# Kernel start-up: packed attention weight loads, the first batch's layernorm divided between VectorE and GpSimd, and a finer-grained hand-off of the q/k parts

A Trainium2 kernel in raw Bass, reviewed for correctness before it was run.

## The reference

~~~python
import numpy as np
import jax
import jax.numpy as jnp
def _softmax(x, axis=-1):
    return jax.nn.softmax(x, axis=axis)
def _gelu(x):
    return jax.nn.gelu(x, approximate=True)
def _silu(x):
    return jax.nn.silu(x)
def _sigmoid(x):
    return jax.nn.sigmoid(x)
def _layernorm(x, axis=-1, eps=1e-05):
    m = jnp.mean(x, axis=axis, keepdims=True)
    v = jnp.var(x, axis=axis, keepdims=True)
    return (x - m) / jnp.sqrt(v + eps)
def _scatter_add(tgt, idx, src, axis=0):
    return tgt.at[idx].add(src)
def _segment_sum(src, seg, n):
    return jax.ops.segment_sum(src, seg, n)
kernel_name = 'mk_sandwich_d1_jaxref_r8_6a41fa'
def setup_inputs(seed: int=0):
    np.random.seed(seed)
    _w = jnp.asarray
    def _L0_attn_setup():
        import jax, jax.numpy as jnp
        import numpy as np
        D_MODEL = 128
        NUM_HEADS = 16
        D_K = D_MODEL // NUM_HEADS
        key = jax.random.key(seed)
        ks = jax.random.split(key, 9)
        B, T = (2, 256)
        s = 1.0 / np.sqrt(D_MODEL)
        return {'x': jax.random.normal(ks[0], (B, T, D_MODEL), dtype=jnp.float32), 'w_q': jax.random.normal(ks[1], (D_MODEL, D_MODEL), dtype=jnp.float32) * s, 'b_q': jnp.zeros((D_MODEL,), dtype=jnp.float32), 'w_k': jax.random.normal(ks[2], (D_MODEL, D_MODEL), dtype=jnp.float32) * s, 'b_k': jnp.zeros((D_MODEL,), dtype=jnp.float32), 'w_v': jax.random.normal(ks[3], (D_MODEL, D_MODEL), dtype=jnp.float32) * s, 'b_v': jnp.zeros((D_MODEL,), dtype=jnp.float32), 'w_o': jax.random.normal(ks[4], (D_MODEL, D_MODEL), dtype=jnp.float32) * s, 'b_o': jnp.zeros((D_MODEL,), dtype=jnp.float32)}
    _L0_attn_in = _L0_attn_setup()
    def _L0_ffn_setup():
        import jax, jax.numpy as jnp
        import numpy as np
        HIDDEN = 128
        MOE_INTER = 64
        SHARED_INTER = 256
        N_EXPERTS = 32
        TOP_K = 6
        N_GROUP = 8
        TOPK_GROUP = 4
        ROUTED_SCALE = 2.5
        def _relu2(x):
            return jnp.square(jax.nn.relu(x))
        def _router(x, gate_w, e_bias):
            T = x.shape[0]
            logits = x.astype(jnp.float32) @ gate_w.astype(jnp.float32).T
            scores = jax.nn.sigmoid(logits)
            sc = scores + e_bias[None, :]
            g = sc.reshape(T, N_GROUP, N_EXPERTS // N_GROUP)
            group_scores = jax.lax.top_k(g, 2)[0].sum(-1)
            group_idx = jax.lax.top_k(group_scores, TOPK_GROUP)[1]
            group_mask = jnp.zeros_like(group_scores).at[jnp.arange(T)[:, None], group_idx].set(1.0)
            score_mask = jnp.repeat(group_mask, N_EXPERTS // N_GROUP, axis=1)
            masked = jnp.where(score_mask > 0, sc, 0.0)
            topk_idx = jax.lax.stop_gradient(jax.lax.top_k(masked, TOP_K)[1])
            topk_w = jnp.take_along_axis(scores, topk_idx, axis=1)
            topk_w = topk_w / (topk_w.sum(-1, keepdims=True) + 1e-20)
            topk_w = topk_w * ROUTED_SCALE
            return (topk_idx, topk_w)
        if __name__ == '__main__':
            out = reference(**setup_inputs())
            print(out.shape, out.dtype)
        key = jax.random.key(seed)
        ks = jax.random.split(key, 6)
        s = 0.02
        return {'hidden_states': jax.random.normal(ks[0], (2, 128, HIDDEN), jnp.float32), 'gate_w': jax.random.normal(ks[1], (N_EXPERTS, HIDDEN), jnp.float32) * s, 'e_bias': jnp.zeros((N_EXPERTS,), jnp.float32), 'up_w': jax.random.normal(ks[2], (N_EXPERTS, MOE_INTER, HIDDEN), jnp.float32) * s, 'down_w': jax.random.normal(ks[3], (N_EXPERTS, HIDDEN, MOE_INTER), jnp.float32) * s, 'shared_up_w': jax.random.normal(ks[4], (SHARED_INTER, HIDDEN), jnp.float32) * s, 'shared_down_w': jax.random.normal(ks[5], (HIDDEN, SHARED_INTER), jnp.float32) * s}
    _L0_ffn_in = _L0_ffn_setup()
    _d = {'L0_attn_x': _L0_attn_in['x'], 'L0_attn_w_q': _L0_attn_in['w_q'], 'L0_attn_b_q': _L0_attn_in['b_q'], 'L0_attn_w_k': _L0_attn_in['w_k'], 'L0_attn_b_k': _L0_attn_in['b_k'], 'L0_attn_w_v': _L0_attn_in['w_v'], 'L0_attn_b_v': _L0_attn_in['b_v'], 'L0_attn_w_o': _L0_attn_in['w_o'], 'L0_attn_b_o': _L0_attn_in['b_o'], 'L0_ffn_gate_w': _L0_ffn_in['gate_w'], 'L0_ffn_e_bias': _L0_ffn_in['e_bias'], 'L0_ffn_up_w': _L0_ffn_in['up_w'], 'L0_ffn_down_w': _L0_ffn_in['down_w'], 'L0_ffn_shared_up_w': _L0_ffn_in['shared_up_w'], 'L0_ffn_shared_down_w': _L0_ffn_in['shared_down_w']}
    _x0 = _d['L0_attn_x']
    _d['L0_attn_x'] = jax.random.normal(jax.random.fold_in(jax.random.key(seed), 1), (16, 256, 128), dtype=_x0.dtype)
    del _x0
    return _d
def reference(L0_attn_x, L0_attn_w_q, L0_attn_b_q, L0_attn_w_k, L0_attn_b_k, L0_attn_w_v, L0_attn_b_v, L0_attn_w_o, L0_attn_b_o, L0_ffn_gate_w, L0_ffn_e_bias, L0_ffn_up_w, L0_ffn_down_w, L0_ffn_shared_up_w, L0_ffn_shared_down_w):
    def _L0_attn_ref(x, w_q, b_q, w_k, b_k, w_v, b_v, w_o, b_o):
        import jax, jax.numpy as jnp
        import numpy as np
        D_MODEL = 128
        NUM_HEADS = 16
        D_K = D_MODEL // NUM_HEADS
        B, T, D = x.shape
        H, dk = (NUM_HEADS, D_K)
        def proj(w, b):
            y = jnp.einsum('btd,ed->bte', x, w) + b
            return y.reshape(B, T, H, dk).transpose(0, 2, 1, 3)
        q = proj(w_q, b_q)
        k = proj(w_k, b_k)
        v = proj(w_v, b_v)
        scores = jnp.einsum('bhtd,bhsd->bhts', q, k) / jnp.sqrt(jnp.float32(dk))
        attn = jax.nn.softmax(scores, axis=-1)
        out = jnp.einsum('bhts,bhsd->bhtd', attn, v)
        out = out.transpose(0, 2, 1, 3).reshape(B, T, D)
        return jnp.einsum('btd,ed->bte', out, w_o) + b_o
    def _L0_ffn_ref(hidden_states, gate_w, e_bias, up_w, down_w, shared_up_w, shared_down_w):
        import jax, jax.numpy as jnp
        import numpy as np
        HIDDEN = 128
        MOE_INTER = 64
        SHARED_INTER = 256
        N_EXPERTS = 32
        TOP_K = 6
        N_GROUP = 8
        TOPK_GROUP = 4
        ROUTED_SCALE = 2.5
        def _relu2(x):
            return jnp.square(jax.nn.relu(x))
        def _router(x, gate_w, e_bias):
            T = x.shape[0]
            logits = x.astype(jnp.float32) @ gate_w.astype(jnp.float32).T
            scores = jax.nn.sigmoid(logits)
            sc = scores + e_bias[None, :]
            g = sc.reshape(T, N_GROUP, N_EXPERTS // N_GROUP)
            group_scores = jax.lax.top_k(g, 2)[0].sum(-1)
            group_idx = jax.lax.top_k(group_scores, TOPK_GROUP)[1]
            group_mask = jnp.zeros_like(group_scores).at[jnp.arange(T)[:, None], group_idx].set(1.0)
            score_mask = jnp.repeat(group_mask, N_EXPERTS // N_GROUP, axis=1)
            masked = jnp.where(score_mask > 0, sc, 0.0)
            topk_idx = jax.lax.stop_gradient(jax.lax.top_k(masked, TOP_K)[1])
            topk_w = jnp.take_along_axis(scores, topk_idx, axis=1)
            topk_w = topk_w / (topk_w.sum(-1, keepdims=True) + 1e-20)
            topk_w = topk_w * ROUTED_SCALE
            return (topk_idx, topk_w)
        if __name__ == '__main__':
            out = reference(**setup_inputs())
            print(out.shape, out.dtype)
        B, S, H = hidden_states.shape
        x = hidden_states.reshape(-1, H)
        T = x.shape[0]
        topk_idx, topk_w = _router(x, gate_w, e_bias)
        combine = jnp.zeros((T, N_EXPERTS), topk_w.dtype).at[jnp.arange(T)[:, None], topk_idx].add(topk_w)
        h = _relu2(jnp.einsum('th,eih->tei', x, up_w))
        h = h * combine[:, :, None]
        moe_out = jnp.einsum('tei,ehi->th', h, down_w)
        shared = _relu2(x @ shared_up_w.T) @ shared_down_w.T
        return (moe_out + shared).reshape(B, S, H)
    x = L0_attn_x
    x = x + _layernorm(_L0_attn_ref(_layernorm(x, axis=-1), L0_attn_w_q, L0_attn_b_q, L0_attn_w_k, L0_attn_b_k, L0_attn_w_v, L0_attn_b_v, L0_attn_w_o, L0_attn_b_o), axis=-1)
    x = x + _layernorm(_L0_ffn_ref(_layernorm(x, axis=-1), L0_ffn_gate_w, L0_ffn_e_bias, L0_ffn_up_w, L0_ffn_down_w, L0_ffn_shared_up_w, L0_ffn_shared_down_w), axis=-1)
    return x
_drawn_inputs = setup_inputs
def setup_inputs(seed=0):
    import zlib
    import numpy as np
    out = dict(_drawn_inputs(seed))
    spreads = {'L0_attn_b_q': (0.0, 0.1),
     'L0_attn_b_k': (0.0, 0.1),
     'L0_attn_b_v': (0.0, 0.1),
     'L0_attn_b_o': (0.0, 0.1),
     'L0_ffn_e_bias': (0.0, 0.1)}
    factors = {}
    for name, (base, spread) in spreads.items():
        noise = np.random.default_rng([zlib.crc32(name.encode()), seed]).standard_normal(out[name].shape)
        drawn = base * np.exp(spread * noise) if base else spread * noise
        out[name] = jnp.asarray(drawn.astype(out[name].dtype))
    for name, factor in factors.items():
        out[name] = (out[name] * factor).astype(out[name].dtype)
    return out
~~~

## The kernel before

This version passed the check below.

Parts that the change does not touch are left out, as marked.

~~~python
from contextlib import ExitStack
import numpy as np
import concourse.bass as bass
from concourse import mybir
F32 = mybir.dt.float32
BF16 = mybir.dt.bfloat16
F32R = mybir.dt.float32r
I32 = mybir.dt.int32
ALU = mybir.AluOpType
ACT = mybir.ActivationFunctionType
AX = mybir.AxisListType
P = 128
NB, T, D = 16, 256, 128
H, DK = 16, 8
TH = T // P
NT = NB * TH
NBLK = H // 2
UB = NBLK // 2
NU = 2 * NB
SLOTS = 6
Q_PARTS = (0, 0, 0, 1, 1, 2)
K_PARTS = (0, 1, 2, 0, 1, 0)
QK_ROWS = SLOTS * DK
M_ROWS = 3
DIFF_ROWS = QK_ROWS + M_ROWS
HALF = P // 2
RING = 6
XSLOT = 2
LEAD = 3
S1_RING, S2_RING = 3, 2
SCALE = float(DK) ** -0.5
KEY_HEADS = (1, 0)
VC = 32
E, EI, GROUPS, TOPG, TOPK = 32, 64, 8, 4, 6
ROUTED_SCALE = 2.5
SI = 256
TILE = 512
NTILE = NB * T // TILE
C4 = TILE // P
RBLK = E * EI // P
SBLK = SI // P
FBLK = RBLK + SBLK
HRING = URING = 4
CGROUP, CRING = 2, 4
NGROUP = RBLK // CGROUP
ROOT_SCALE = ROUTED_SCALE ** 0.5
AHEAD = 4
FIRST = TH * AHEAD
ROUTE_AT = ((3, 4, 5, 6, 7, 8, 9, 11),
            (0, 1, 2, 3, 4, 5, 6, 8))
SPREAD_AT = (13, 11)
NORM_Y_AT = ((3, 4, 5, 6), (1, 3, 4, 5))
NORM_X1_AT = ((12, 13, 14, 15), (11, 12, 13, 14))
ROUTE_FIRST = {(NB - 3, 12): 0, (NB - 3, 14): 1, (NB - 2, 1): 2, (NB - 2, 4): 3, (NB - 2, 8): 4, (NB - 2, 9): 5,
               (NB - 2, 10): 6, (NB - 2, 12): 7}
PREP = (5, 8)
NORM_S = (1, 4, 7, 8)
LAG = 3
HIGH_MASK = -(1 << 12)
CUT = TILE // P
NCUT = -(-FBLK // CUT)
CUT_BATCH = 4
EPS = 1e-5
RSQRT_MAGIC = 0x5F3759DF
ONE_TWICE = float(np.array([0x3F803F80], np.uint32).view(np.float32)[0])
LN_LINKS = 5
RT_LINKS = 16
ABSENT, TAKEN = -3.0e38, 3.0e38
class Link:
    def __init__(self, eng, sem, base):
        self.eng, self.sem, self.base, self.n = eng, sem, base, 0
    def __call__(self, instruction):
        self.n += 1
        instruction.then_inc(self.sem, 1)
        self.eng.wait_ge(self.sem, self.base + self.n)
def block_kernel(nc, x, wq, wk, wv, wo, bq, bk, bv, bo, gate, ebias, up, shup, down, shdown,
                 ident_f, ident_b, out):
    with ExitStack() as ctx:
        def sb(name, shape, dt=F32):
            return ctx.enter_context(nc.sbuf_tensor(name, shape, dt))
        def ps(name, shape):
            return ctx.enter_context(nc.psum_tensor(name, shape, F32))
        def sem(name):
            return ctx.enter_context(nc.semaphore(name))
        q_scratch = nc.dram_tensor("q_scratch", (NB, SLOTS, 4, DK, UB, T), BF16).ap()
        k_scratch = nc.dram_tensor("k_scratch", (NB, SLOTS, 4, DK, UB, T), BF16).ap()
        c_scratch = nc.dram_tensor("c_scratch", (NTILE, NGROUP, 2, CGROUP, TILE), F32).ap()
        xbig = sb("xbig", [P, NT, D])
        ybig = sb("ybig", [P, NT, D])
        wq_sb, wk_sb = sb("wq_sb", [P, D]), sb("wk_sb", [P, D])
        wv_sb, wo_sb = sb("wv_sb", [P, D]), sb("wo_sb", [P, D])
        bqk_sb = sb("bqk_sb", [P, 2])
        bv_sb, bo_sb = sb("bv_sb", [P, D]), sb("bo_sb", [P, D])
        gate_sb = sb("gate_sb", [P, E])
        ebias_sb = sb("ebias_sb", [P, C4, E])
        up_hi, up_lo = sb("up_hi", [P, FBLK, P], F32R), sb("up_lo", [P, FBLK, P], F32R)
        down_sb = sb("down_sb", [P, FBLK, D])
        idf, idb = sb("idf", [P, P]), sb("idb", [P, P], BF16)
        stats, stats2, stats3, stats4 = (sb(n, [P, c, 6]) for n, c in (
            ("stats", NT), ("stats2", C4), ("stats3", C4), ("stats4", C4)))
        rs1, nm1 = sb("rs1", [P, NT]), sb("nm1", [P, NT])
        rs2, nm2 = sb("rs2", [P, C4]), sb("nm2", [P, C4])
        rs3, nm3 = sb("rs3", [P, C4]), sb("nm3", [P, C4])
        rs4, nm4 = sb("rs4", [P, C4]), sb("nm4", [P, C4])
        nw_v, nw_t, nw_m, nw_d, nw_h = (sb(f"nw_{n}", [P, NT]) for n in "vtmdh")
        work2, work3, work4 = ([sb(f"work{k}_{n}", [P, C4]) for n in "vtmdh"] for k in (2, 3, 4))
        tiny = sb("tiny", [P, 2])
        power = sb("power", [P, NT])
        xn = sb("xn", [P, TH, D])
        xnT = [sb(f"xnT{i}", [P, T]) for i in range(3)]
        q_parts = [sb(f"q_parts{i}", [P, 3, T], BF16) for i in range(2)]
        k_parts = [sb(f"k_parts{i}", [P, 3, T], BF16) for i in range(2)]
        q_rest, k_rest = sb("q_rest", [P, T]), sb("k_rest", [P, T])
        qp = [sb(f"qp{i}", [P, UB, T], BF16) for i in range(RING)]
        kp = [sb(f"kp{i}", [P, UB, T], BF16) for i in range(RING)]
# ... lines 116 to 135 left out
        G_ALL, E_ALL = GROUPS + 8 - TOPG, E + 8 - TOPK
# ... lines 137 to 156 left out
        pX, pY = ps("pX", [P, TILE]), ps("pY", [P, TILE])
        pXb = pX[:, :].bitcast(BF16)
        pU = [pS1[i][:, :] for i in range(2)] + [pS2[i][:, :, :].rearrange("p a b -> p (a b)") for i in range(2)]
        pF = [pS1[2][:, :], pY[:, :]]
        pN = pO[:, :, :].rearrange("p a b -> p (a b)")
        xq_loaded = [sem(f"xq_loaded{i}") for i in range(3)]
        wqk_loaded = sem("wqk_loaded")
        wa_loaded = sem("wa_loaded")
        wb_loaded = sem("wb_loaded")
        tiny_set = sem("tiny_set")
        preset = sem("preset")
        ones_set = sem("ones_set")
        ln1_done = sem("ln1_done")
        ln1_stats = sem("ln1_stats")
        ln1_rest_done = sem("ln1_rest_done")
        ln1_rest_link = sem("ln1_rest_link")
        ln1_link = sem("ln1_link")
        xn_done = sem("xn_done")
        xnT_done = sem("xnT_done")
        xnT_kept = sem("xnT_kept")
        qk_done = sem("qk_done")
        part1_done = sem("part1_done")
        rest_done = sem("rest_done")
        part2_done = sem("part2_done")
        part3_done = sem("part3_done")
        scratch_done = [sem(f"scratch_done{i}") for i in range(2)]
        packed = [sem(f"packed{i}") for i in range(RING)]
# ... lines 184 to 230 left out
        rect_done = sem("rect_done")
        sq_done = sem("sq_done")
        down_done = sem("down_done")
        fT_kept = sem("fT_kept")
        f_done = sem("f_done")
        ln4_done = sem("ln4_done")
        fn_done = sem("fn_done")
        var4_done, root4_done = sem("var4_done"), sem("root4_done")
        ln4_last = sem("ln4_last")
        ot_done = sem("ot_done")
        ot_last = sem("ot_last")
        stored = [sem(f"stored{i}") for i in range(2)]
        N_WQK, N_WA, N_WB = 5, 5, 9
        N_PARTS = 16 * 6
        Y_ALL = NB
        block = ctx.enter_context(nc.Block())
        def x1_bank(i):
            return pX[:, :] if i < 2 else pF[(i - 1) % 2]
        def part3(eng, wait, b):
            wait(part2_done, b + 1)
            eng.tensor_tensor(q_parts[b % 2][:, 2], q_rest[:, :], q_parts[b % 2][:, 1], ALU.subtract)
            eng.tensor_tensor(k_parts[b % 2][:, 2], k_rest[:, :], k_parts[b % 2][:, 1],
                              ALU.subtract).then_inc(part3_done, 1)
        def norm_chain(eng, wait, link, st, work, rs, nm, before_write=None, fused=False):
            v, t, m, d, half = work
            even, odd = st[:, :, 0:3], st[:, :, 3:6]
            eng.tensor_tensor(d, even[:, :, 1], odd[:, :, 1], ALU.subtract)
            eng.tensor_tensor(m, even[:, :, 1], odd[:, :, 1], ALU.add)
            link(eng.tensor_tensor(v, even[:, :, 2], odd[:, :, 2], ALU.add))
            eng.tensor_tensor(d, d, d, ALU.mult)
            eng.tensor_scalar(m, m, -0.5, None, ALU.mult)
            link(eng.tensor_scalar(v, v, 1.0 / D, EPS, ALU.mult, ALU.add))
            link(eng.tensor_scalar(d, d, 0.25, None, ALU.mult))
            link(eng.tensor_tensor(v, v, d, ALU.add))
            if before_write:
                wait(*before_write)
            if not fused:
                link(eng.tensor_tensor(rs, v, power[:, 0:v.shape[-1]], ALU.pow))
                return eng.tensor_tensor(nm, m, rs, ALU.mult)
            eng.tensor_scalar(half, v, -0.5, None, ALU.mult)
            link(eng.tensor_scalar(rs.bitcast(I32), v.bitcast(I32), -0.5, float(RSQRT_MAGIC), ALU.mult, ALU.add))
            for _ in range(3):
                link(eng.tensor_tensor(t, rs, rs, ALU.mult))
                link(eng.tensor_tensor(t, t, half, ALU.mult))
                link(eng.scalar_tensor_tensor(out=rs, in0=t, scalar=1.5, in1=rs, op0=ALU.add, op1=ALU.mult))
            return eng.tensor_tensor(nm, m, rs, ALU.mult)
        @block.sync
        def _(sp):
            xd = x.rearrange("(n p) d -> p n d", p=P)
            sp.dma_start(xbig[:, 0:TH], xd[:, 0:TH]).then_inc(xq_loaded[0], 16)
            sp.dma_start(idf[:, :], ident_f).then_inc(wqk_loaded, 16)
            sp.dma_start(wq_sb[:, :], wq).then_inc(wqk_loaded, 16)
            sp.dma_start(wk_sb[:, :], wk).then_inc(wqk_loaded, 16)
            sp.dma_start(bqk_sb[:, 0:1], bq.unsqueeze(1)).then_inc(wqk_loaded, 16)
            sp.dma_start(bqk_sb[:, 1:2], bk.unsqueeze(1)).then_inc(wqk_loaded, 16)
            sp.dma_start(xbig[:, TH:FIRST], xd[:, TH:FIRST]).then_inc(xq_loaded[1], 16)
            sp.dma_start(wv_sb[:, :], wv).then_inc(wa_loaded, 16)
            sp.dma_start(bv_sb[:, :], bv.unsqueeze(0).to_broadcast((P, D))).then_inc(wa_loaded, 16)
            sp.dma_start(idb[:, :], ident_b).then_inc(wa_loaded, 16)
            sp.dma_start(wo_sb[:, :], wo).then_inc(wa_loaded, 16)
            sp.dma_start(bo_sb[:, :], bo.unsqueeze(0).to_broadcast((P, D))).then_inc(wa_loaded, 16)
            sp.dma_start(xbig[:, FIRST:NT], xd[:, FIRST:NT]).then_inc(xq_loaded[2], 16)
            def write_parts(b):
                sp.wait_ge(part3_done, b + 1)
                for parts, which, scratch in ((q_parts[b % 2], Q_PARTS, q_scratch), (k_parts[b % 2], K_PARTS, k_scratch)):
                    s = 0
                    while s < SLOTS:
                        n = 1
                        step = which[s + 1] - which[s] if s + 1 < SLOTS else 0
                        while s + n < SLOTS and step in (0, 1) and which[s + n] - which[s + n - 1] == step:
                            n += 1
                        dst = scratch[b, s:s + n].rearrange("s u d j t -> (u d j) s t")
                        src = (parts[:, which[s]:which[s] + n, :] if n > 1 and step
                               else parts[:, which[s]:which[s] + 1, :].to_broadcast((P, n, T)))
                        sp.dma_start(dst, src).then_inc(scratch_done[b % 2], 16)
                        s += n
            def load_unit(u):
# ... lines 308 to 311 left out
                for hh in range(2):
                    rows = slice(HALF * hh, HALF * hh + QK_ROWS)
                    for dst, scratch in ((qp[u % RING][rows], q_scratch), (kp[u % RING][rows], k_scratch)):
                        sp.dma_start(dst, scratch[b, :, 2 * half + hh].rearrange("s d j t -> s d (j t)")
                                     ).then_inc(packed[u % RING], 16)
            def load_max(u):
# ... lines 318 to 322 left out
            write_parts(0)
            sp.wait_ge(ones_set, 1)
            load_unit(0)
            load_unit(1)
# ... lines 327 to 356 left out
            def load_c(i, g):
# ... lines 358 to 363 left out
                sp.dma_start(c_ring[n % CRING][:, :, :],
                             c_scratch[i, g].rearrange("r k t -> r (k t)").unsqueeze(0).to_broadcast((EI, 2, CGROUP * TILE))
                             ).then_inc(c_loaded[n % CRING], 16)
            def store(i):
# ... lines 368 to 374 left out
                        store(i - 2)
            store(NTILE - 2)
            for half in range(2):
                sp.wait_ge(ot_last, half + 1)
                c = C4 // 2 * half
                sp.dma_start(od[:, NT - C4 + c:NT - C4 // 2 + c], ot[(NTILE - 1) % 2][:, c:c + C4 // 2]
                             ).then_inc(stored[(NTILE - 1) % 2], 16)
            sp.wait_ge(stored[0], 16 * (NTILE // 2))
            sp.wait_ge(stored[1], 16 * (NTILE // 2 + 1))
        @block.gpsimd
        def _(pool):
            nc.gpsimd.memset(tiny[:, 0:1], 0.0).then_inc(tiny_set, 1)
            for i in range(RING):
                ins = nc.gpsimd.memset(kp[i][:, :, :].rearrange("p a b -> p (a b)").bitcast(F32), ONE_TWICE)
            ins.then_inc(ones_set, 1)
            nc.gpsimd.memset(m_zero[:, :, :, :], 0.0)
            nc.gpsimd.memset(power[:, :], -0.5)
            for tile, n in ((g_score, GROUPS), (g_best, TOPG), (masked, E), (e_best, TOPK)):
                nc.gpsimd.memset(tile[:, :, n:], ABSENT)
            for i in range(2):
                nc.gpsimd.memset(vv[i][:, :, :, DK + 1:VC], 0.0)
                ins = nc.gpsimd.memset(vv[i][:, :, :, DK:DK + 1], 1.0)
            ins.then_inc(preset, 1)
            def split_max(u):
                pool.wait_ge(max_done, 2 * UB * (u + 1))
                if u >= 1:
                    pool.wait_ge(mT_done, u)
                link = Link(pool, mparts_link, 3 * u)
                m, zero = mneg[u % 2], m_zero[:, :, :, :]
                link(nc.gpsimd.tensor_tensor(m_parts[:, :, :, 0], m[:, :, :, :], zero, ALU.add))
                link(nc.gpsimd.tensor_tensor(m_rest[:, :, :, :], m[:, :, :, :], m_parts[:, :, :, 0], ALU.subtract))
                link(nc.gpsimd.tensor_tensor(m_parts[:, :, :, 1], m_rest[:, :, :, :], zero, ALU.add))
                nc.gpsimd.tensor_tensor(m_parts[:, :, :, 2], m_rest[:, :, :, :], m_parts[:, :, :, 1],
                                        ALU.subtract).then_inc(mparts_done, 1)
            def norm(i, link_sem, stats_sem, st, work, rs, nm, used, ready):
                link = Link(pool, link_sem, LN_LINKS * i)
                pool.wait_ge(stats_sem, i + 1)
                norm_chain(nc.gpsimd, pool.wait_ge, link, st[:, :, :],
                           [w[:, :] for w in work], rs[:, :], nm[:, :],
                           (used, i) if i >= 1 else None).then_inc(ready, 1)
                assert link.n == LN_LINKS
            def part2(b):
                pool.wait_ge(rest_done, b + 1)
                nc.gpsimd.tensor_copy(q_parts[b % 2][:, 1], q_rest[:, :])
                nc.gpsimd.tensor_copy(k_parts[b % 2][:, 1], k_rest[:, :]).then_inc(part2_done, 1)
            def norm_x(b):
                pool.wait_ge(ln1_rest_done, 2)
                pool.wait_ge(xnT_done, b)
                for th in range(TH):
                    t = TH * b + th
                    ins = nc.gpsimd.tensor_scalar(xn[:, th], xbig[:, t], rs1[:, t:t + 1], nm1[:, t:t + 1],
                                                  ALU.mult, ALU.add)
                ins.then_inc(xn_done, 1)
            def chain_y(i):
                norm(i, ln2_link, y_stats, stats2, work2, rs2, nm2, yn_done, ln2_done)
# ... lines 430 to 433 left out
            def root_of_sum(i):
                pool.wait_ge(wsum_done, i + 1)
                nc.gpsimd.tensor_tensor(w_root[:, :], w_sum[:, :], power[:, 0:C4], ALU.pow).then_inc(wroot_done, 1)
            def residual1(i):
                pool.wait_ge(yn_done, i + 1)
                xi = xbig[:, C4 * i:C4 * (i + 1)]
                nc.gpsimd.tensor_tensor(xi, xi, yn[:, :, :], ALU.add).then_inc(x1_done, 1)
            def residual2(i):
                pool.wait_ge(fn_done, i + 1)
                if i >= 2:
                    pool.wait_ge(stored[i % 2], 16 * (i // 2))
                nc.gpsimd.tensor_tensor(ot[i % 2][:, :, :], xbig[:, C4 * i:C4 * (i + 1)], fn[:, :, :],
                                        ALU.add).then_inc(ot_done, 1)
            def chain_x(n, t0, t1):
                pool.wait_ge(ln1_stats, n + 1)
                norm_chain(nc.gpsimd, pool.wait_ge, Link(pool, ln1_rest_link, LN_LINKS * n), stats[:, t0:t1],
                           [w[:, t0:t1] for w in (nw_v, nw_t, nw_m, nw_d, nw_h)],
                           rs1[:, t0:t1], nm1[:, t0:t1]).then_inc(ln1_rest_done, 1)
            chain_x(0, TH, FIRST)
            for u in range(NU):
                split_max(u)
                if u == 0:
                    part3(nc.gpsimd, pool.wait_ge, 2)
                    chain_x(1, FIRST, NT)
                if u % 2 == 0 and u >= 2:
                    if u // 2 + 2 < NB:
                        part2(u // 2 + 2)
                        part3(nc.gpsimd, pool.wait_ge, u // 2 + 2)
                    if u // 2 + 3 < NB:
                        norm_x(u // 2 + 3)
# ... lines 464 to 472 left out
            for i in range(NTILE):
# ... lines 474 to 482 left out
                    chain_y(i + 3)
                if i >= 1:
                    residual2(i - 1)
            pool.wait_ge(var4_done, 1)
            nc.gpsimd.tensor_tensor(rs4[:, :], work4[0][:, :], power[:, 0:C4], ALU.pow).then_inc(root4_done, 1)
        @block.scalar
        def _(act):
            def normalise(out_, in_, rs, nm):
                return nc.scalar.activation(out_, in_, ACT.Identity, bias=nm, scale=rs)
            def copy(out_, in_):
                return nc.scalar.activation(out_, in_, ACT.Copy)
            def norm_x(b):
                act.wait_ge(*((ln1_done, 1) if b == 0 else (ln1_rest_done, 1 if TH * b < FIRST else 2)))
                if b >= 1:
                    act.wait_ge(xnT_done, b)
                for th in range(TH):
                    t = TH * b + th
                    ins = normalise(xn[:, th], xbig[:, t], rs1[:, t:t + 1], nm1[:, t:t + 1])
                ins.then_inc(xn_done, 1)
            def keep_xnT(b):
                act.wait_ge(xnT_done, b + 1)
                if b >= 3:
                    act.wait_ge(v_done, b - 2)
                copy(xnT[b % 3][:, :], pX[:, 0:T]).then_inc(xnT_kept, 1)
            def part1_q(b):
                act.wait_ge(qk_done, b + 1)
                if b >= 2:
                    act.wait_ge(scratch_done[b % 2], N_PARTS * (b // 2))
                nc.scalar.activation(q_parts[b % 2][:, 0], pX[:, 0:T], ACT.Identity, bias=bqk_sb[:, 0:1])
            def part1_k(b):
                nc.scalar.activation(k_parts[b % 2][:, 0], pX[:, T:2 * T], ACT.Identity,
                                     bias=bqk_sb[:, 1:2]).then_inc(part1_done, 1)
            def part1(b):
                part1_q(b)
                part1_k(b)
            def part2(b):
                assert b < AHEAD
                act.wait_ge(rest_done, b + 1)
                copy(q_parts[b % 2][:, 1], q_rest[:, :])
                copy(k_parts[b % 2][:, 1], k_rest[:, :]).then_inc(part2_done, 1)
            def keep_mT(u):
                act.wait_ge(mT_done, u + 1)
# ... lines 525 to 601 left out
                copy(fT_sb[:, :], pF[i % 2]).then_inc(fT_kept, 1)
            def norm_f(i, c):
                if c == 0:
                    act.wait_ge(ln4_done, i + 1)
                    if i >= 1:
                        act.wait_ge(ot_done, i)
                ins = normalise(fn[:, c], pN[:, D * c:D * (c + 1)], rs4[:, c:c + 1], nm4[:, c:c + 1])
                if c == C4 - 1:
                    ins.then_inc(fn_done, 1)
            act.wait_ge(tiny_set, 1)
            nc.scalar.activation(tiny[:, 1:2], tiny[:, 0:1], ACT.Exp)
            act.wait_ge(wqk_loaded, 16 * N_WQK)
            act.wait_ge(xq_loaded[0], 16)
            for b in range(AHEAD):
                if b == 1:
                    act.wait_ge(xq_loaded[1], 16)
                if b == AHEAD - 1:
                    keep_mT(0)
                norm_x(b)
                keep_xnT(b)
                part1(b)
                if b + 1 < AHEAD:
                    part2(b)
            keep_mT(1)
            act.wait_ge(xq_loaded[2], 16)
            for b in range(NB):
                proj = b + AHEAD < NB
                last = b == NB - 1
                for s in range(H):
                    exp(b, s)
                    if s == 3 and b >= 1:
# ... lines 633 to 690 left out
                            keep_xT(i + 2)
                    if i >= 1:
                        if k == 2:
                            keep_fT(i - 1)
                        if 14 <= k < 14 + C4:
                            norm_f(i - 1, k - 14)
            keep_fT(NTILE - 1)
        @block.vector
        def _(dve):
            def rest(b):
                dve.wait_ge(part1_done, b + 1)
                if b >= 1:
                    dve.wait_ge(part3_done, b)
                for i, (left, parts) in enumerate(((q_rest, q_parts[b % 2]), (k_rest, k_parts[b % 2]))):
                    ins = nc.vector.scalar_tensor_tensor(out=left[:, :], in0=pX[:, T * i:T * (i + 1)],
                                                         scalar=bqk_sb[:, i:i + 1], in1=parts[:, 0],
                                                         op0=ALU.add, op1=ALU.subtract)
                ins.then_inc(rest_done, 1)
            def keep_v(b):
                dve.wait_ge(v_done, b + 1)
                if b >= 2:
                    dve.wait_ge(pv_done, 4 * (b - 1))
                nc.vector.tensor_tensor(vv[b % 2][:, :, :, 0:DK],
                                        pY[:, 0:T].rearrange("p (a h d) -> p a h d", a=TH, h=H),
                                        bv_sb[:, :].rearrange("p (h d) -> p h d", h=H).unsqueeze(1)
                                        .to_broadcast((P, TH, H, DK)),
                                        ALU.add).then_inc(v_kept, 1)
            def row_max(u, k, hh):
                if k == 0 and hh == 0 and u >= 2:
# ... lines 720 to 722 left out
                nc.vector.tensor_reduce(mneg[u % 2][:, :, hh, k], pS1[n % S1_RING][:, :].rearrange("p (a s) -> p a s", a=TH),
                                        AX.X, ALU.max, negate=True).then_inc(max_done, 1)
            def norm_o(b, th):
                dve.wait_ge(o_done, TH * b + th + 1)
# ... lines 727 to 731 left out
                nc.vector.tensor_tensor(o_sb[:, th].rearrange("p (h d) -> p h d", h=H), o[:, :, 0:DK],
                                        o_rec[:, th].unsqueeze(2).to_broadcast((P, H, DK)),
                                        ALU.mult).then_inc(o_kept, 1)
            def keep_y(b):
                dve.wait_ge(y_done, b + 1)
                nc.vector.tensor_tensor(ybig[:, TH * b:TH * (b + 1)],
                                        pY[:, 0:T].rearrange("p (a e) -> p a e", a=TH),
                                        bo_sb[:, :].unsqueeze(1).to_broadcast((P, TH, D)),
                                        ALU.add).then_inc(y_kept, 1)
            def stats_y(i):
                dve.wait_ge(y_kept, 2 * (i + 1))
# ... lines 743 to 769 left out
            def route(link, i, step):
# ... lines 771 to 804 left out
                if step == 6:
                    link(nc.vector.tensor_reduce(w_sum[:, :], comb[:, :, :], AX.X, ALU.add))
                    nc.vector.tensor_scalar(w_sum[:, :], w_sum[:, :], 1e-20, None, ALU.add).then_inc(wsum_done, 1)
                if step == 7:
                    dve.wait_ge(wroot_done, i + 1)
                    nc.vector.scalar_tensor_tensor(out=root_c[:, :, :], in0=root_c[:, :, :], scalar=ROOT_SCALE,
                                                   in1=w_root[:, :].unsqueeze(2).to_broadcast((P, C4, E)),
                                                   op0=ALU.mult, op1=ALU.mult).then_inc(c_done, 1)
                    assert link.n == RT_LINKS, link.n
            def cut_x(i):
# ... lines 815 to 823 left out
                if i >= 2:
                    dve.wait_ge(up_done, FBLK * (i - 1))
                nc.vector.tensor_tensor(x_lo[i % 2], xT[:, :], x_cut[:, :], ALU.subtract).then_inc(xlo_done, 1)
            def cut_up(c):
                if c == 0:
                    dve.wait_ge(wb_loaded, 16 * N_WB)
                else:
                    dve.wait_ge(whi_done, c)
# ... lines 832 to 837 left out
                nc.vector.tensor_tensor(up_lo[:, blocks].rearrange("p a b -> p (a b)"), up_in[c], bits,
                                        ALU.subtract).then_inc(wlo_done, 1)
            def rect(i, k):
                n = FBLK * i + k
# ... lines 842 to 846 left out
                if k < SBLK:
                    nc.vector.tensor_scalar(r_sb[n % URING][:, :], pU[n % URING], 0.0, None,
                                            ALU.max).then_inc(rect_done, 1)
                    return
                group, at = divmod(RBLK * i + k - SBLK, CGROUP)
                if at == 0:
                    dve.wait_ge(c_loaded[group % CRING], 16 * (group // CRING + 1))
                nc.vector.scalar_tensor_tensor(out=r_sb[n % URING][:, :], in0=pU[n % URING], scalar=0.0,
                                               in1=c_ring[group % CRING][:, at], op0=ALU.max,
                                               op1=ALU.mult).then_inc(rect_done, 1)
            link = Link(dve, ln1_link, 0)
            dve.wait_ge(xq_loaded[0], 16)
            for t in range(TH):
                ins = nc.vector.bn_stats(stats[:, t, :], xbig[:, t])
            link(ins)
            norm_chain(nc.vector, dve.wait_ge, link, stats[:, 0:TH],
                       [w[:, 0:TH] for w in (nw_v, nw_t, nw_m, nw_d, nw_h)],
                       rs1[:, 0:TH], nm1[:, 0:TH], fused=True).then_inc(ln1_done, 1)
            dve.wait_ge(xq_loaded[1], 16)
            for t in range(TH, FIRST):
                ins = nc.vector.bn_stats(stats[:, t, :], xbig[:, t])
            ins.then_inc(ln1_stats, 1)
            dve.wait_ge(wqk_loaded, 16 * N_WQK)
            rest(0)
            part3(nc.vector, dve.wait_ge, 0)
            dve.wait_ge(wa_loaded, 16 * N_WA)
            dve.wait_ge(preset, 1)
            keep_v(0)
            dve.wait_ge(xq_loaded[2], 16)
            for t in range(FIRST, FIRST + NT // 3):
                nc.vector.bn_stats(stats[:, t, :], xbig[:, t])
            rest(1)
            part3(nc.vector, dve.wait_ge, 1)
            for t in range(FIRST + NT // 3, NT):
                ins = nc.vector.bn_stats(stats[:, t, :], xbig[:, t])
            ins.then_inc(ln1_stats, 1)
            rest(2)
# ... lines 884 to 945 left out
            link(nc.vector.scalar_tensor_tensor(out=d, in0=d, scalar=0.25, in1=d, op0=ALU.mult, op1=ALU.mult))
            nc.vector.tensor_tensor(v, v, d, ALU.add).then_inc(var4_done, 1)
            dve.wait_ge(fn_done, NTILE - 1)
            dve.wait_ge(ot_done, NTILE - 1)
# ... lines 950 to 960 left out
        def _(pe):
            mm, tr = nc.tensor.matmul, nc.tensor.transpose
            def transpose_x(b):
                pe.wait_ge(xn_done, b + 1)
                for th in range(TH):
                    ins = tr(pX[:, P * th:P * (th + 1)], xn[:, th], idf[:, :])
                ins.then_inc(xnT_done, 1)
            def project_q(b):
                pe.wait_ge(xnT_kept, b + 1)
                mm(pX[:, 0:T], wq_sb[:, :], xnT[b % 3][:, :], start=True, stop=True)
            def project_k(b):
                mm(pX[:, T:2 * T], wk_sb[:, :], xnT[b % 3][:, :], start=True, stop=True).then_inc(qk_done, 1)
            def project_v(b):
                pe.wait_ge(xnT_kept, b + 1)
# ... lines 975 to 1072 left out
            def up_block(i, k):
# ... lines 1074 to 1085 left out
                mm(bank, up_hi[:, block], x_lo[i % 2], start=False, stop=False)
                mm(bank, up_lo[:, block], x_hi[i % 2], start=False, stop=True).then_inc(up_done, 1)
            def down_block(n):
                i, k = divmod(n, FBLK)
# ... lines 1090 to 1099 left out
            def transpose_f(i):
# ... lines 1101 to 1105 left out
                ins.then_inc(f_done, 1)
            pe.wait_ge(wqk_loaded, 16 * N_WQK)
            def project(b):
                if b >= 1:
# ... lines 1110 to 1113 left out
            for b in range(AHEAD - 1):
                project(b)
                if b == 0:
                    pe.wait_ge(wa_loaded, 16 * N_WA)
                    project_v(0)
            for u in range(LEAD):
# ... lines 1120 to 1130 left out
            for b in range(NB):
                proj = b + AHEAD < NB
                last = b == NB - 1
                for j in range(NBLK):
# ... lines 1135 to 1157 left out
                    if j == 3:
                        if b >= 1:
                            pe.wait_ge(*((y_kept, b - 1) if last else (v_kept, b + 2)))
                            transpose_o(b - 1, 0)
                        if not last:
# ... lines 1163 to 1167 left out
                        elif b == NB - 3:
                            pe.wait_ge(wb_loaded, 16 * N_WB)
                            logits(0)
                    if j == 4:
# ... lines 1172 to 1185 left out
                    if j == 6:
# ... lines 1187 to 1189 left out
                        if 2 * b + 3 < NU:
                            pe.wait_ge(*((o_kept, TH * b) if b >= 1 else (xnT_kept, AHEAD + 1)))
                            transpose_max(2 * b + 3)
                    if j == 7:
# ... lines 1194 to 1203 left out
            for i in range(NTILE):
                for k in range(FBLK):
# ... lines 1206 to 1226 left out
                    if i + 1 < NTILE:
                        if i == 0 and k == 1:
                            pe.wait_ge(o_kept, TH * (NB - 1))
                            transpose_x1(1)
                        if k == (2 if i == 0 else 0):
                            logits(i + 1)
                        if k == SPREAD_AT[i >= 1]:
                            transpose_c(i + 1)
                        if k == 17 - (i >= 1) and i + 2 < NTILE:
                            pe.wait_ge(*((fT_kept, i) if i >= 1 else (y_kept, NB)))
                            transpose_x1(i + 2)
            for n in range(FBLK * NTILE - LAG, FBLK * NTILE):
                down_block(n)
            transpose_f(NTILE - 1)
def kernel(**inputs):
    import ml_dtypes
    import concourse.bacc as bacc
    from concourse.bass_utils import run_bass_kernel_spmd
    a = {k: np.asarray(v) for k, v in inputs.items()}
    order = lambda w: w.reshape((2, UB, 2, DK) + w.shape[1:]).transpose(
        (0, 2, 3, 1) + tuple(range(4, 3 + w.ndim))).reshape(w.shape)
    names = ["x", "wq", "wk", "wv", "wo", "bq", "bk", "bv", "bo", "gate", "ebias", "up", "shup", "down", "shdown",
             "ident_f", "ident_b"]
    arrays = {
        "x": a["L0_attn_x"].reshape(NB * T, D),
        "wq": order(a["L0_attn_w_q"]).T,
        "wk": order(a["L0_attn_w_k"]).T,
        "wv": a["L0_attn_w_v"].T,
        "wo": a["L0_attn_w_o"].T,
        "bq": order(a["L0_attn_b_q"]),
        "bk": order(a["L0_attn_b_k"]),
        "bv": a["L0_attn_b_v"],
        "bo": a["L0_attn_b_o"],
        "gate": a["L0_ffn_gate_w"].T,
        "ebias": a["L0_ffn_e_bias"],
        "up": a["L0_ffn_up_w"].reshape(NGROUP, 2, CGROUP, EI, D).transpose(4, 0, 2, 3, 1).reshape(D, RBLK, P),
        "shup": a["L0_ffn_shared_up_w"].reshape(SI // P, P, D).transpose(2, 0, 1),
        "down": a["L0_ffn_down_w"].reshape(NGROUP, 2, CGROUP, D, EI).transpose(4, 1, 0, 2, 3).reshape(P, RBLK, D),
        "shdown": a["L0_ffn_shared_down_w"].reshape(D, SI // P, P).transpose(2, 1, 0),
        "ident_f": np.eye(P, dtype=np.float32),
        "ident_b": np.eye(P, dtype=ml_dtypes.bfloat16),
    }
    nc = bacc.Bacc("TRN2", target_bir_lowering=False, num_devices=1)
    args, maps = [], {}
    for name in names:
        v = np.ascontiguousarray(arrays[name])
        maps[f"in_{name}"] = v
        args.append(nc.dram_tensor(f"in_{name}", v.shape, mybir.dt.from_np(v.dtype), kind="ExternalInput").ap())
    args.append(nc.dram_tensor("out_x", (NB * T, D), F32, kind="ExternalOutput").ap())
    block_kernel(nc, *args)
    r = run_bass_kernel_spmd(nc, [maps], core_ids=[0])
    return r.results[0]["out_x"].reshape(NB, T, D)
~~~

## The change

The change shortens the path to the first attention projection. Ten small loads for identity, projection weights and biases become two packed loads plus the bf16 identity. The first batch's layernorm no longer uses a Newton iteration: VectorE forms the variance and centres x while GpSimd takes the power -0.5, and VectorE then scales straight into `xn`, leaving ScalarE out. `part3` now signals once for q and once for k, so the sync engine can write the q parts to scratch while the k remainder is still being computed.

~~~diff
--- before.py
+++ after.py
@@ -72,10 +72,10 @@
     def __call__(self, instruction):
         self.n += 1
         instruction.then_inc(self.sem, 1)
         self.eng.wait_ge(self.sem, self.base + self.n)
-def block_kernel(nc, x, wq, wk, wv, wo, bq, bk, bv, bo, gate, ebias, up, shup, down, shdown,
-                 ident_f, ident_b, out):
+def block_kernel(nc, x, wqk, wvo, gate, ebias, up, shup, down, shdown,
+                 ident_b, out):
     with ExitStack() as ctx:
         def sb(name, shape, dt=F32):
             return ctx.enter_context(nc.sbuf_tensor(name, shape, dt))
         def ps(name, shape):
@@ -86,17 +86,17 @@
         k_scratch = nc.dram_tensor("k_scratch", (NB, SLOTS, 4, DK, UB, T), BF16).ap()
         c_scratch = nc.dram_tensor("c_scratch", (NTILE, NGROUP, 2, CGROUP, TILE), F32).ap()
         xbig = sb("xbig", [P, NT, D])
         ybig = sb("ybig", [P, NT, D])
-        wq_sb, wk_sb = sb("wq_sb", [P, D]), sb("wk_sb", [P, D])
-        wv_sb, wo_sb = sb("wv_sb", [P, D]), sb("wo_sb", [P, D])
-        bqk_sb = sb("bqk_sb", [P, 2])
-        bv_sb, bo_sb = sb("bv_sb", [P, D]), sb("bo_sb", [P, D])
+        wqk_sb, wvo_sb = sb("wqk_sb", [P, 3 * D + 2]), sb("wvo_sb", [P, 4 * D])
+        idf, wq_sb, wk_sb = (wqk_sb[:, D * i:D * (i + 1)] for i in range(3))
+        bqk_sb = wqk_sb[:, 3 * D:3 * D + 2]
+        wv_sb, wo_sb, bv_sb, bo_sb = (wvo_sb[:, D * i:D * (i + 1)] for i in range(4))
         gate_sb = sb("gate_sb", [P, E])
         ebias_sb = sb("ebias_sb", [P, C4, E])
         up_hi, up_lo = sb("up_hi", [P, FBLK, P], F32R), sb("up_lo", [P, FBLK, P], F32R)
         down_sb = sb("down_sb", [P, FBLK, D])
-        idf, idb = sb("idf", [P, P]), sb("idb", [P, P], BF16)
+        idb = sb("idb", [P, P], BF16)
         stats, stats2, stats3, stats4 = (sb(n, [P, c, 6]) for n, c in (
             ("stats", NT), ("stats2", C4), ("stats3", C4), ("stats4", C4)))
         rs1, nm1 = sb("rs1", [P, NT]), sb("nm1", [P, NT])
         rs2, nm2 = sb("rs2", [P, C4]), sb("nm2", [P, C4])
@@ -165,9 +165,9 @@
         wb_loaded = sem("wb_loaded")
         tiny_set = sem("tiny_set")
         preset = sem("preset")
         ones_set = sem("ones_set")
-        ln1_done = sem("ln1_done")
+        var1_done, root1_done = sem("var1_done"), sem("root1_done")
         ln1_stats = sem("ln1_stats")
         ln1_rest_done = sem("ln1_rest_done")
         ln1_rest_link = sem("ln1_rest_link")
         ln1_link = sem("ln1_link")
@@ -239,17 +239,18 @@
         ln4_last = sem("ln4_last")
         ot_done = sem("ot_done")
         ot_last = sem("ot_last")
         stored = [sem(f"stored{i}") for i in range(2)]
-        N_WQK, N_WA, N_WB = 5, 5, 9
+        N_WQK, N_WA, N_WB = 1, 2, 9
         N_PARTS = 16 * 6
         Y_ALL = NB
         block = ctx.enter_context(nc.Block())
         def x1_bank(i):
             return pX[:, :] if i < 2 else pF[(i - 1) % 2]
         def part3(eng, wait, b):
             wait(part2_done, b + 1)
-            eng.tensor_tensor(q_parts[b % 2][:, 2], q_rest[:, :], q_parts[b % 2][:, 1], ALU.subtract)
+            eng.tensor_tensor(q_parts[b % 2][:, 2], q_rest[:, :], q_parts[b % 2][:, 1],
+                              ALU.subtract).then_inc(part3_done, 1)
             eng.tensor_tensor(k_parts[b % 2][:, 2], k_rest[:, :], k_parts[b % 2][:, 1],
                               ALU.subtract).then_inc(part3_done, 1)
         def norm_chain(eng, wait, link, st, work, rs, nm, before_write=None, fused=False):
             v, t, m, d, half = work
@@ -277,23 +278,17 @@
         @block.sync
         def _(sp):
             xd = x.rearrange("(n p) d -> p n d", p=P)
             sp.dma_start(xbig[:, 0:TH], xd[:, 0:TH]).then_inc(xq_loaded[0], 16)
-            sp.dma_start(idf[:, :], ident_f).then_inc(wqk_loaded, 16)
-            sp.dma_start(wq_sb[:, :], wq).then_inc(wqk_loaded, 16)
-            sp.dma_start(wk_sb[:, :], wk).then_inc(wqk_loaded, 16)
-            sp.dma_start(bqk_sb[:, 0:1], bq.unsqueeze(1)).then_inc(wqk_loaded, 16)
-            sp.dma_start(bqk_sb[:, 1:2], bk.unsqueeze(1)).then_inc(wqk_loaded, 16)
+            sp.dma_start(wqk_sb[:, :], wqk).then_inc(wqk_loaded, 16)
             sp.dma_start(xbig[:, TH:FIRST], xd[:, TH:FIRST]).then_inc(xq_loaded[1], 16)
-            sp.dma_start(wv_sb[:, :], wv).then_inc(wa_loaded, 16)
-            sp.dma_start(bv_sb[:, :], bv.unsqueeze(0).to_broadcast((P, D))).then_inc(wa_loaded, 16)
+            sp.dma_start(wvo_sb[:, :], wvo).then_inc(wa_loaded, 16)
             sp.dma_start(idb[:, :], ident_b).then_inc(wa_loaded, 16)
-            sp.dma_start(wo_sb[:, :], wo).then_inc(wa_loaded, 16)
-            sp.dma_start(bo_sb[:, :], bo.unsqueeze(0).to_broadcast((P, D))).then_inc(wa_loaded, 16)
             sp.dma_start(xbig[:, FIRST:NT], xd[:, FIRST:NT]).then_inc(xq_loaded[2], 16)
             def write_parts(b):
-                sp.wait_ge(part3_done, b + 1)
-                for parts, which, scratch in ((q_parts[b % 2], Q_PARTS, q_scratch), (k_parts[b % 2], K_PARTS, k_scratch)):
+                for i, (parts, which, scratch) in enumerate(((q_parts[b % 2], Q_PARTS, q_scratch),
+                                                             (k_parts[b % 2], K_PARTS, k_scratch))):
+                    sp.wait_ge(part3_done, 2 * b + i + 1)
                     s = 0
                     while s < SLOTS:
                         n = 1
                         step = which[s + 1] - which[s] if s + 1 < SLOTS else 0
@@ -383,13 +378,16 @@
             sp.wait_ge(stored[1], 16 * (NTILE // 2 + 1))
         @block.gpsimd
         def _(pool):
             nc.gpsimd.memset(tiny[:, 0:1], 0.0).then_inc(tiny_set, 1)
+            nc.gpsimd.memset(power[:, :], -0.5)
             for i in range(RING):
                 ins = nc.gpsimd.memset(kp[i][:, :, :].rearrange("p a b -> p (a b)").bitcast(F32), ONE_TWICE)
             ins.then_inc(ones_set, 1)
             nc.gpsimd.memset(m_zero[:, :, :, :], 0.0)
-            nc.gpsimd.memset(power[:, :], -0.5)
+            pool.wait_ge(ones_set, 1)
+            pool.wait_ge(var1_done, 1)
+            nc.gpsimd.tensor_tensor(rs1[:, 0:TH], nw_v[:, 0:TH], power[:, 0:TH], ALU.pow).then_inc(root1_done, 1)
             for tile, n in ((g_score, GROUPS), (g_best, TOPG), (masked, E), (e_best, TOPK)):
                 nc.gpsimd.memset(tile[:, :, n:], ABSENT)
             for i in range(2):
                 nc.gpsimd.memset(vv[i][:, :, :, DK + 1:VC], 0.0)
@@ -491,11 +489,10 @@
                 return nc.scalar.activation(out_, in_, ACT.Identity, bias=nm, scale=rs)
             def copy(out_, in_):
                 return nc.scalar.activation(out_, in_, ACT.Copy)
             def norm_x(b):
-                act.wait_ge(*((ln1_done, 1) if b == 0 else (ln1_rest_done, 1 if TH * b < FIRST else 2)))
-                if b >= 1:
-                    act.wait_ge(xnT_done, b)
+                act.wait_ge(ln1_rest_done, 1 if TH * b < FIRST else 2)
+                act.wait_ge(xnT_done, b)
                 for th in range(TH):
                     t = TH * b + th
                     ins = normalise(xn[:, th], xbig[:, t], rs1[:, t:t + 1], nm1[:, t:t + 1])
                 ins.then_inc(xn_done, 1)
@@ -610,15 +607,15 @@
                     ins.then_inc(fn_done, 1)
             act.wait_ge(tiny_set, 1)
             nc.scalar.activation(tiny[:, 1:2], tiny[:, 0:1], ACT.Exp)
             act.wait_ge(wqk_loaded, 16 * N_WQK)
-            act.wait_ge(xq_loaded[0], 16)
             for b in range(AHEAD):
                 if b == 1:
                     act.wait_ge(xq_loaded[1], 16)
                 if b == AHEAD - 1:
                     keep_mT(0)
-                norm_x(b)
+                if b >= 1:
+                    norm_x(b)
                 keep_xnT(b)
                 part1(b)
                 if b + 1 < AHEAD:
                     part2(b)
@@ -699,9 +696,9 @@
         def _(dve):
             def rest(b):
                 dve.wait_ge(part1_done, b + 1)
                 if b >= 1:
-                    dve.wait_ge(part3_done, b)
+                    dve.wait_ge(part3_done, 2 * b)
                 for i, (left, parts) in enumerate(((q_rest, q_parts[b % 2]), (k_rest, k_parts[b % 2]))):
                     ins = nc.vector.scalar_tensor_tensor(out=left[:, :], in0=pX[:, T * i:T * (i + 1)],
                                                          scalar=bqk_sb[:, i:i + 1], in1=parts[:, 0],
                                                          op0=ALU.add, op1=ALU.subtract)
@@ -858,11 +855,22 @@
             dve.wait_ge(xq_loaded[0], 16)
             for t in range(TH):
                 ins = nc.vector.bn_stats(stats[:, t, :], xbig[:, t])
             link(ins)
-            norm_chain(nc.vector, dve.wait_ge, link, stats[:, 0:TH],
-                       [w[:, 0:TH] for w in (nw_v, nw_t, nw_m, nw_d, nw_h)],
-                       rs1[:, 0:TH], nm1[:, 0:TH], fused=True).then_inc(ln1_done, 1)
+            even, odd = stats[:, 0:TH, 0:3], stats[:, 0:TH, 3:6]
+            d, m, v = (w[:, 0:TH] for w in (nw_d, nw_m, nw_v))
+            nc.vector.tensor_tensor(d, even[:, :, 1], odd[:, :, 1], ALU.subtract)
+            nc.vector.tensor_tensor(m, even[:, :, 1], odd[:, :, 1], ALU.add)
+            link(nc.vector.tensor_tensor(v, even[:, :, 2], odd[:, :, 2], ALU.add))
+            nc.vector.tensor_scalar(v, v, 1.0 / D, EPS, ALU.mult, ALU.add)
+            link(nc.vector.scalar_tensor_tensor(out=d, in0=d, scalar=0.25, in1=d, op0=ALU.mult, op1=ALU.mult))
+            nc.vector.tensor_tensor(v, v, d, ALU.add).then_inc(var1_done, 1)
+            link(nc.vector.scalar_tensor_tensor(out=xn[:, :, :], in0=m.unsqueeze(2).to_broadcast((P, TH, D)), scalar=-0.5,
+                                                in1=xbig[:, 0:TH], op0=ALU.mult, op1=ALU.add))
+            dve.wait_ge(root1_done, 1)
+            for th in range(TH):
+                ins = nc.vector.tensor_scalar(xn[:, th], xn[:, th], rs1[:, th:th + 1], None, ALU.mult)
+            ins.then_inc(xn_done, 1)
             dve.wait_ge(xq_loaded[1], 16)
             for t in range(TH, FIRST):
                 ins = nc.vector.bn_stats(stats[:, t, :], xbig[:, t])
             ins.then_inc(ln1_stats, 1)
@@ -1244,27 +1252,22 @@
     from concourse.bass_utils import run_bass_kernel_spmd
     a = {k: np.asarray(v) for k, v in inputs.items()}
     order = lambda w: w.reshape((2, UB, 2, DK) + w.shape[1:]).transpose(
         (0, 2, 3, 1) + tuple(range(4, 3 + w.ndim))).reshape(w.shape)
-    names = ["x", "wq", "wk", "wv", "wo", "bq", "bk", "bv", "bo", "gate", "ebias", "up", "shup", "down", "shdown",
-             "ident_f", "ident_b"]
+    names = ["x", "wqk", "wvo", "gate", "ebias", "up", "shup", "down", "shdown",
+             "ident_b"]
     arrays = {
         "x": a["L0_attn_x"].reshape(NB * T, D),
-        "wq": order(a["L0_attn_w_q"]).T,
-        "wk": order(a["L0_attn_w_k"]).T,
-        "wv": a["L0_attn_w_v"].T,
-        "wo": a["L0_attn_w_o"].T,
-        "bq": order(a["L0_attn_b_q"]),
-        "bk": order(a["L0_attn_b_k"]),
-        "bv": a["L0_attn_b_v"],
-        "bo": a["L0_attn_b_o"],
+        "wqk": np.concatenate([np.eye(P, dtype=np.float32), order(a["L0_attn_w_q"]).T, order(a["L0_attn_w_k"]).T,
+                               order(a["L0_attn_b_q"])[:, None], order(a["L0_attn_b_k"])[:, None]], axis=1),
+        "wvo": np.concatenate([a["L0_attn_w_v"].T, a["L0_attn_w_o"].T, np.broadcast_to(a["L0_attn_b_v"], (P, D)),
+                               np.broadcast_to(a["L0_attn_b_o"], (P, D))], axis=1),
         "gate": a["L0_ffn_gate_w"].T,
         "ebias": a["L0_ffn_e_bias"],
         "up": a["L0_ffn_up_w"].reshape(NGROUP, 2, CGROUP, EI, D).transpose(4, 0, 2, 3, 1).reshape(D, RBLK, P),
         "shup": a["L0_ffn_shared_up_w"].reshape(SI // P, P, D).transpose(2, 0, 1),
         "down": a["L0_ffn_down_w"].reshape(NGROUP, 2, CGROUP, D, EI).transpose(4, 1, 0, 2, 3).reshape(P, RBLK, D),
         "shdown": a["L0_ffn_shared_down_w"].reshape(D, SI // P, P).transpose(2, 1, 0),
-        "ident_f": np.eye(P, dtype=np.float32),
         "ident_b": np.eye(P, dtype=ml_dtypes.bfloat16),
     }
     nc = bacc.Bacc("TRN2", target_bir_lowering=False, num_devices=1)
     args, maps = [], {}
~~~

## The check

The check is the build for the chip, then a run in the instruction-level simulator with its race detector on. The run must end, and the outputs must be finite and agree with the reference within bounds. The ways it can end:

A. it passes
B. a data race: two accesses to the same memory (SBUF, PSUM or DRAM) that nothing orders, a PSUM bank conflict among them
C. a semaphore race: a wait that different increments can meet, or an increment or clear that is not ordered with a wait and can change what the wait sees
D. deadlock or hang: instructions wait on each other for ever, whether the build finds the cycle, the simulator stops, or the run times out
E. NaN or inf turns up in an output or on the way
F. wrong values: finite, but they differ from the reference by more than the check allows
G. a read of memory that was never written or still holds another tile's data, or an access out of bounds
H. the build refuses the kernel: no space, an operand or instruction that the hardware rules do not allow, or a check of the builder such as low-precision accumulation
I. the chip stops the program with an error

## The review, before the run

**`part3_done`, now two increments per batch.** This is the widest edit.
- After batch b the count is 2b+2. `write_parts` waits for `2 * b + i + 1`: 2b+1 before the q DMAs, 2b+2 before the k DMAs.
- `rest(b)` overwrites both `q_rest` and `k_rest`, and waits for `2 * b`, which is both increments of batch b-1.
- The producer moves from VectorE (b = 0, 1) to GpSimd (b = 2 on). GpSimd's `part3(2)` waits `part2_done` 3, which follows ScalarE's `part2(2)`. That follows `rest(2)` on VectorE, which waited for count 4. All increments are therefore in one order, and no wait can be met by the wrong one.
- Within one engine the q increment precedes the k increment. The kernel already relies on in-order completion, as with `max_done` and the single `ones_set` after six memsets.
- Slots 0 and 1 of `q_parts` are covered through `part1_done`, `rest_done` and `part2_done`, all upstream of the q increment.
- Reuse is still guarded: `part1_q(b)` waits for `N_PARTS * (b // 2)`, and each batch still issues 3 + 3 DMAs of 16.

**First-batch layernorm on VectorE.**
- `d` and `m` complete before the linked `v`. The `tensor_scalar` on `v` completes before the linked `d`. The last add therefore reads finished operands.
- Variance is (M2e + M2o)/128 + eps + d²/4. Centring is `m * -0.5 + x`, with m the sum of the two half means. Both match the old chain.
- The centred `xn` is linked before it is scaled in place, and `root1_done` orders the read of `rs1`.
- `nm1[:, 0:TH]` is no longer written. The visible readers start at b = 1 on ScalarE and b = 4 on GpSimd, so nothing reads it.

**GpSimd root.**
- `power` is set before the `kp` memsets, and `pool.wait_ge(ones_set, 1)` waits on a later instruction of the same engine, so `power` is complete.
- `nw_v[:, 0:TH]` is ordered by `var1_done`. `chain_x(0, TH, FIRST)` uses disjoint columns.
- The same `pow` form is already used on this engine.

**Deadlock.**
- VectorE needs only `xq_loaded[0]` to reach `var1_done`. GpSimd needs only its own memsets and that signal to raise `root1_done`.
- Delaying `preset` only delays `keep_v(0)`, which VectorE reaches after `xn_done`.
- SP's new first wait is weaker than the old one, and the k increment does not depend on SP.

**`xn` and `xn_done`.** VectorE gives count 1, ScalarE 2 to 4, GpSimd the rest. `norm_x(1)` waits `xnT_done` 1, which follows PE's wait on VectorE's signal. Both the write-after-read and the increment order hold.

**Dropped `xq_loaded[0]` wait on ScalarE.** It no longer reads `xbig[:, 0:TH]` there. VectorE still waits for that load, and the later `residual1` is downstream of VectorE.

**Packed loads.**
- Host order eye, wq, wk, bq, bk matches `idf, wq_sb, wk_sb` at columns 0, 128, 256 and `bqk_sb` at 384. `wvo` order is wv, wo, bv, bo on both sides.
- Dtype stays fp32. `names` matches the new argument list.
- One load raises `wqk_loaded` to 16 and two raise `wa_loaded` to 32, matching `N_WQK, N_WA = 1, 2`. PE, ScalarE and VectorE wait before using these columns.
- SBUF use is 1544 + 2048 bytes per partition, the same as the seven matrices plus the bias pair.

**Operand rules.** All VectorE inputs start at partition 0, so the Trainium skill's hazard for two SBUF inputs in different quadrants ("VectorE: DVE Perf Modes") does not arise. GpSimd touches no PSUM here. The step-0 broadcast of `m` resembles operands already in the kernel.

**Numerics.** Batch 0 now takes the `pow` route of the other batches. Its rounding change is at the fp32 level, with only a remote chance of flipping a router choice.

**Least trusted place.** `part3_done`: an old-scale wait, or a leftover use of `ln1_done`, in the omitted lines would break. Both visible waits were rescaled, and the omitted lines are stated to be untouched.

A 92%, B 2%, C 2%, D 1%, E 0.5%, F 1%, G 0.5%, H 1%, I 0%.

Forecast: A

## The result

The version passed the check. It also gave the right result on a Trainium2 chip.

## An earlier try

An earlier version of this change failed with a data race:

~~~text
RaceCondition: Single-core race (core 0)
READ(power) without proper synchronization with prior op WRITE(power) which is Pool instruction #6, but this READ is only synchronized with Pool instructions through #4.
Prior Instruction I-649 :  PL Memset out=[dt.float32@power_set:[[32, 128], [1, 32]]] mode=Const constant=3204448256 
Current Instruction I-658 :  PL TensorTensor wait:S[var1_done]>=1 out=[dt.float32@rs1_set:[[32, 128], [1, 2]]] in=[dt.float32@nw_v_set:[[32, 128], [1, 2]], dt.float32@power_set:[[32, 128], [1, 2]]] op=AluOpType.pow  update:S[root1_done]++1
~~~

From that version to this one:

~~~diff
--- before.py
+++ after.py
@@ -378,18 +378,19 @@
             sp.wait_ge(stored[1], 16 * (NTILE // 2 + 1))
         @block.gpsimd
         def _(pool):
             nc.gpsimd.memset(tiny[:, 0:1], 0.0).then_inc(tiny_set, 1)
             nc.gpsimd.memset(power[:, :], -0.5)
             for i in range(RING):
                 ins = nc.gpsimd.memset(kp[i][:, :, :].rearrange("p a b -> p (a b)").bitcast(F32), ONE_TWICE)
             ins.then_inc(ones_set, 1)
             nc.gpsimd.memset(m_zero[:, :, :, :], 0.0)
+            pool.wait_ge(ones_set, 1)
             pool.wait_ge(var1_done, 1)
             nc.gpsimd.tensor_tensor(rs1[:, 0:TH], nw_v[:, 0:TH], power[:, 0:TH], ALU.pow).then_inc(root1_done, 1)
             for tile, n in ((g_score, GROUPS), (g_best, TOPG), (masked, E), (e_best, TOPK)):
                 nc.gpsimd.memset(tile[:, :, n:], ABSENT)
             for i in range(2):
                 nc.gpsimd.memset(vv[i][:, :, :, DK + 1:VC], 0.0)
                 ins = nc.gpsimd.memset(vv[i][:, :, :, DK:DK + 1], 1.0)
             ins.then_inc(preset, 1)
             def split_max(u):
~~~

## Why

**`power` on GpSimd is the place the earlier try decides.** That try differs in the printed lines by `pool.wait_ge(ones_set, 1)` alone. The detector stopped it: the `pow` reads `power`, and the memset of `power` is Pool instruction #6, while the read "is only synchronized with Pool instructions through #4". The named writer is the `power` memset: constant 3204448256 is 0xBF000000, which is -0.5.

Program order on one engine did not count as ordering. The wait on `var1_done` could not help either: it is VectorE's signal, and VectorE does not wait for the `power` memset before raising it.

The added wait works because `ones_set` is raised by the last `kp` memset, which comes after `nc.gpsimd.memset(power[:, :], -0.5)` in the same queue. Two lines together carry this. If the `power` memset had stayed below the `kp` memsets, as before the change, the `ones_set` increment would come ahead of it and would not cover it (not run).

The old `pow` reads needed no such wait of their own. In `norm_chain`, `pow` follows several `link(...)` calls. Each waits on a GpSimd instruction later than the `power` memset. The `pow` reads outside it, in `root_of_sum` and for `rs4`, come after `chain_x(0, TH, FIRST)` in the same queue. The new `pow` has no link ahead of it in the GpSimd queue.

**`xn` on VectorE.** Centring writes `xn` and the scaling loop reads it in place. The `link(...)` around the centring orders the two. `dve.wait_ge(root1_done, 1)` orders only `rs1`, because GpSimd does not wait for the centring. Without the link, the scaling would rest on VectorE's program order, which the Trainium skill ("VectorE: DVE Perf Modes") says does not make a same-engine read after write safe (not run).

**`v`, `d` and `m`.** `m` and the first `d` precede the linked sum into `v`. The scaling of `v` precedes the linked update of `d`. The last add raises `var1_done` itself, and GpSimd waits for that before it reads `nw_v`.

**`part3_done`.** Each batch now adds two, so batch b ends at 2b+2. `write_parts` waits for 2b+1 before the q copies and 2b+2 before the k copies. `rest` waits for `2 * b`, both increments of the batch before.

Had `rest` kept `b`, then `rest(3)` would wait for 3. Batches 0 and 1 already give 4. Batch 2's `part3` runs on GpSimd, so nothing printed would keep VectorE from overwriting `q_rest` and `k_rest` while GpSimd still read them (not run). For b = 1 the overwrite of `k_rest`, and for b = 2 that of both, would rest on VectorE's program order, since VectorE itself ran `part3(0)` and `part3(1)` (not run).

**Packed loads.** One DMA brings `wqk_loaded` to 16 and two bring `wa_loaded` to 32, matching `N_WQK, N_WA, N_WB = 1, 2, 9`. Host column order and the SBUF slices agree: eye, wq, wk at 0, 128 and 256, the biases at 384; and wv, wo, bv, bo.

**Numbers.** Centring with `m * -0.5` plus x and then scaling by the root gives the same normalised row, up to rounding. `nm1[:, 0:TH]` is left unwritten, and the printed readers start at later batches.

**What the evidence does not settle.** The earlier try ended at its first race and says nothing of the rest. The final pass covers the rest, but no run isolates the link on `xn` or the rescaled waits. Whether the change is faster is not shown.

## On a chip

This version gave the right result on a Trainium2 chip, so for it the question is closed as far as that result goes. Whether the chip would have gone wrong without the `ones_set` wait is open (not run): the Trainium skill ("GPSIMD Engine Reference") describes stale reads when a core reads partitions that another core wrote, and in this `pow` each partition reads its own `power`.

## The review in hindsight

The review was right. The deciding step is the line "`power` is set before the `kp` memsets, and `pool.wait_ge(ones_set, 1)` waits on a later instruction of the same engine, so `power` is complete." It names both the placement of the memset and the wait. The earlier try shows that the check needed the wait, and the pass shows that it was enough for that race.

One sentence there is true of the operation but says nothing of ordering: "The same `pow` form is already used on this engine." The form is the same but the ordering is not. The older uses sit behind `link(...)` waits in `norm_chain`, which cover the memset of `power`; the new one has none. The review did not rest on that sentence.

It ranked `part3_done` as the place of least trust, while the only failure shown lay in the GpSimd root. Its counts for `part3_done`, two per batch against 2b+1, 2b+2 and `2 * b`, agree with the pass.

## What to carry to other kernels

When an instruction is lifted out of a chain of linked steps, check every operand it reads, constants set at start-up included, for a wait of its own; the chain may have been covering them. A wait on another engine's semaphore covers this engine's earlier writes only if that engine, directly or through others, waited for them first. Where a wait on one's own later increment is meant to cover an earlier write, check that the increment sits on an engine instruction that comes after that write, not on a nop or a DMA; here the order of the two lines is part of the fix.
